# A change to a kernel

A Trainium2 kernel in raw Bass. Each change is traced through the code before it is run; then its result is given, and at the end why.

## The inputs

From the reference program:

~~~python
kernel_name = 'mk_xattn_ffn_d2_seqx_r8_c9b1b0'
~~~

The reference program's inputs, by name, type and shape:

~~~text
x: float32 [4, 512, 128]
ctx_768: float32 [4, 77, 96]
L0_xattn_Wq: float32 [128, 128]
L0_xattn_bq: float32 [128]
L0_xattn_Wk: float32 [96, 128]
L0_xattn_bk: float32 [128]
L0_xattn_Wv: float32 [96, 128]
L0_xattn_bv: float32 [128]
L0_xattn_Wo: float32 [128, 128]
L0_xattn_bo: float32 [128]
L0_ffn_Ws1: float32 [128, 64]
L0_ffn_Ws2: float32 [64, 128]
L0_ffn_W1: float32 [8, 128, 64]
L0_ffn_W2: float32 [8, 64, 128]
L0_ffn_Wr: float32 [128, 8]
L1_xattn_Wq: float32 [128, 128]
L1_xattn_bq: float32 [128]
L1_xattn_Wk: float32 [96, 128]
L1_xattn_bk: float32 [128]
L1_xattn_Wv: float32 [96, 128]
L1_xattn_bv: float32 [128]
L1_ffn_Ws: float32 [128, 8]
L1_ffn_bs: float32 [8]
L1_ffn_W1: float32 [8, 128, 512]
L1_ffn_b1: float32 [8, 512]
L1_ffn_W2: float32 [8, 512, 128]
L1_ffn_b2: float32 [8, 128]
~~~

## The kernel

This version passes the check below. Parts that the changes do not touch are left out, as marked.

~~~python
from contextlib import ExitStack
import numpy as np
import concourse.bass as bass
from concourse import mybir
F32 = mybir.dt.float32
BF16 = mybir.dt.bfloat16
F16 = mybir.dt.float16
I32 = mybir.dt.int32
U16 = mybir.dt.uint16
ALU = mybir.AluOpType
ACT = mybir.ActivationFunctionType
X = mybir.AxisListType.X
P = 128
B, T, D = 4, 512, 128
J = T // P
NT = B * J
NK, DC = 77, 96
H = 16
HD = D // H
HK = H * NK
G = 4
GH = H // G
# ... lines 23 to 27 left out
GD = GH * HD
E, F = 8, 512
FC = F // P
CAP = B * T // E
SH = CAP // P
# ... lines 33 to 44 left out
RK = P // E
# ... lines 46 to 51 left out
def constants():
    r = np.arange(P)
    ident = np.eye(P, dtype=np.float32)
# ... lines 55 to 62 left out
    same = r[:, None] // NT == r[None] // NT
    before = (same & (r[:, None] % NT < r[None] % NT)).astype(np.float32)
    ones = np.ones((P, P), np.float32)
    same = same.astype(np.float32)
# ... lines 67 to 76 left out
    level = (r[:, None] % RK + 1).astype(np.float32)
    return {"c_f32": np.concatenate([c32, own, part_mask, level], 1).copy(), "c_bf16": c16, "c_neg": neg16, "c_rows": crow,
            "c_bits": np.ascontiguousarray(cbits)}
def program(nc, a, out):
    NSTEP = BITS // FAST
    K = 1 << FAST
    with ExitStack() as ctx:
        def sb(name, shape, dt=F32):
            return ctx.enter_context(nc.sbuf_tensor(name, shape, dt))
        def sem(name):
            return ctx.enter_context(nc.semaphore(name))
        gather_rows = nc.dram_tensor("gather_rows", (B * T, ROW), F32).ap()
        psum = ctx.enter_context(nc.psum_tensor("psum", [P, 8, 512], F32))
        bank = [psum[:, i, :] for i in range(8)]
        NV = GC * GD
        c32 = sb("c32", [P, P + H + NV + SH + E + GH + 1])
        ident = c32[:, 0:P]
# ... lines 94 to 98 left out
        level = c32[:, P + H + NV + SH + E + GH:]
        c16 = sb("c16", [P, 5 * P + CAP], BF16)
        neg_head = sb("neg_head", [P, HK], BF16)
        ident16, prefix, before, ones16, same16 = (c16[:, i * P:(i + 1) * P] for i in range(5))
# ... lines 103 to 105 left out
        w_kv = sb("w_kv", [DC + 1, 4, D])
        w_q = sb("w_q", [P, 3, D])
        b_q = sb("b_q", [P, 2])
# ... lines 109 to 127 left out
        b_q4 = sb("b_q4", [P, G])
# ... lines 129 to 131 left out
        q_lo = sb("q_lo", [P, 2, T], F16)
        q_stack = sb("q_stack", [P, B, G, T], F16)
        v8 = sb("v8", [P, B, GC, G, GD])
        mrow = sb("mrow", [P, 2, J, H], BF16)
        mT = sb("mT", [P, 2, T], BF16)
        pT = sb("pT", [P, 2, CH, T])
        stats = sb("stats", [P, 4, J, 6])
        mv = sb("mv", [P, 5, J, 2])
        ve = sb("ve", [P, 5, J])
        rstd = sb("rstd", [P, 5, J])
# ... lines 142 to 144 left out
        xn = sb("xn", [P, J, D])
# ... lines 146 to 162 left out
        p1T = sb("p1T", [NK, T])
# ... lines 164 to 173 left out
        found, low, mark = search_state[:, 0:4], search_state[:, 4:5], search_state[:, 5:7]
# ... lines 175 to 195 left out
        scratch = xnT[:, 0, 0:E * NT]
        suspect16 = sb("suspect16", [P, 1], BF16)
# ... lines 198 to 203 stand in the diff
        def logits(ps):
            return ps[:, 0:J * E].rearrange("p (j e) -> p j e", j=J)
        v_ps = prep_ps[0:CW, 0:GC * D]
        mT_ps = prep_ps[0:H, 0:256].bitcast(BF16)
# ... lines 208 to 210 left out
        rank_ps = [(bank[0][:, 0:P], bank[0][:, P:2 * P]), (bank[1][:, 0:3 * P], bank[2][:, 0:3 * P]), (bank[3], bank[7])]
        row_ps = bank[4][:, 0:SH * E].rearrange("p (h e) -> p h e", h=SH)
# ... lines 213 to 219 stand in the diff
        rows_out = [sem(f"rows_out{b}") for b in range(B)]
        got_first, got = sem("got_first"), [sem(f"got{e}") for e in range(E)]
        consts_set, ctxT_ps_done, ctxT_done = sem("consts_set"), sem("ctxT_ps_done"), sem("ctxT_done")
        w_4_done = sem("w_4_done")
# ... lines 224 to 229 stand in the diff
        var_done = [sem(f"var_done{n}") for n in range(4)]
        rstd_done = [sem(f"rstd_done{n}") for n in range(4)]
        xn_done, row_done, centre_done = sem("xn_done"), sem("row_done"), sem("centre_done")
        xnT_ps_done = [sem(f"xnT_ps_done{n}") for n in range(4)]
        xnT_done = [sem(f"xnT_done{n}") for n in range(4)]
        q_ps_done = sem("q_ps_done")
        s_ps_done, max_done, mT_ps_done, mT_done = sem("s_ps_done"), sem("max_done"), sem("mT_ps_done"), sem("mT_done")
# ... lines 237 to 245 left out
        rep_done, spread_ps_done, spread_done, mark_done, act_count_done = (
            sem(n) for n in ("rep_done", "spread_ps_done", "spread_done", "mark_done", "act_count_done"))
# ... lines 248 to 255 left out
        dve_chain, pool_chain = sem("dve_chain"), sem("pool_chain")
        UNITS = B + 1
        halves = ((0, J // 2, (bank[2], bank[3]), bank[5]), (J // 2, J, (bank[0], bank[1]), bank[7]))
        def units(t):
# ... lines 260 to 265 stand in the diff
            return dram[b].rearrange("(p j) d -> p j d", j=J)
        PREFIX = (("fetch", 4), ("rstd0", 2), ("norm0", 1), ("turn0", 1), ("turned0", 1), ("query", 1), ("queried", 1), ("score", 3))
# ... lines 268 to 280 left out
        NAN_N, TILE_N = sum(n for _, n in NAN), sum(n for _, n in TILE)
# ... lines 282 to 284 left out
        class Turns:
            def __init__(self, eng, stages, name, at):
                self.eng, self.at, self.k = eng, at + sum(n for _, n in stages[:[m for m, _ in stages].index(name)]), 0
# ... lines 288 to 298 left out
        at = 0
# ... lines 300 to 357 left out
            go(); go.end(eng.tensor_tensor(spans["rstd"], spans["ve"], half_neg[:, 0:1], ALU.pow))
# ... lines 359 to 369 left out
                go(); go.end(eng.tensor_reduce(spans["one"][:, 0:1], w, X, ALU.min))
                go(); go.end(eng.tensor_tensor(finite, finite, spans["one"][:, 0:1], ALU.min))
# ... lines 372 to 384 left out
        def run_tile(eng, i):
# ... lines 386 to 431 left out
                go(); go.end(eng.tensor_reduce(spans["one"][:, 0:1], w1_, X, ALU.max))
                go(); go.end(eng.tensor_scalar(w1_, w1_, spans["one"][:, 0:1], None, ALU.subtract))
                go = stage("weigh1")
                go(); go.end(eng.tensor_reduce(spans["one"][:, 0:1], w1_, X, ALU.add))
                go(); go.end(eng.reciprocal(spans["one"][:, 0:1], spans["one"][:, 0:1]))
                go(); go.end(eng.tensor_scalar(w1_, w1_, spans["one"][:, 0:1], None, ALU.mult))
# ... lines 438 to 443 left out
                go(); go.end(eng.tensor_reduce(spans["one"][:, 0:1], spans["lg"], X, ALU.max))
                go(); go.end(eng.tensor_scalar(spans["lg"], spans["lg"], spans["one"][:, 0:1], None, ALU.subtract))
                go = stage("share")
                go(); go.end(eng.tensor_reduce(spans["one"][:, 0:1], spans["lg"], X, ALU.add))
# ... lines 448 to 490 left out
            if eng is nc.scalar:
# ... lines 492 to 497 left out
                for c in range(GC):
                    go(); go.end(eng.copy(wT[0:CW, c, :], bank[5 + c][0:CW, :]))
# ... lines 500 to 505 left out
                one("queried1", spans["q"], bank[1][:, 0:P], ACT.Identity, bias=b_q[:, 1:2])
# ... lines 507 to 519 left out
        def _(sp):
            sp.dma_start(x[:, 0:J, :], tokens(a["x"], 0)).then_inc(ld_x[0], 16)
# ... lines 522 to 528 stand in the diff
            for n, w in ((1, "L1_xattn_Wq"), (2, "L0_xattn_Wo")):
                sp.dma_start(w_q[:, n, :], a[w]).then_inc(ld_q, 16)
            sp.dma_start(b_q[:, 1:2], a["L1_xattn_bq"].rearrange("(d o) -> d o", o=1)).then_inc(ld_q, 16)
            sp.dma_start(bo_rows[:], a["L0_xattn_bo"].rearrange("(o d) -> o d", o=1).broadcast_to([P, D])).then_inc(ld_bo, 16)
            sp.dma_start(w_s1[:], a["L0_ffn_Ws1"]).then_inc(ld_ffn, 16)
            sp.dma_start(w_s2[:], a["L0_ffn_Ws2"]).then_inc(ld_ffn, 16)
            sp.dma_start(w_r[:, 0, :], a["L0_ffn_Wr"]).then_inc(ld_rt, 16)
            sp.dma_start(w_r[:, 1, :], a["L1_ffn_Ws"]).then_inc(ld_rt, 16)
            sp.dma_start(bs_rows[:], a["L1_ffn_bs"].rearrange("(o d) -> o d", o=1).broadcast_to([P, E])).then_inc(ld_rt, 16)
            sp.dma_start(tile_rows[:], a["c_rows"]).then_inc(ld_rc, 16)
# ... lines 539 to 546 stand in the diff
                        sp.dma_start(q_stack[r * GD:(r + 1) * GD, b, g, :],
                                     part[g * GD:(g + 1) * GD, b % 2, :]).then_inc(q_stack_done[b], 16)
            stack_queries(1)
            for ph in range(B + 2):
                if ph + 2 < B:
                    stack_queries(ph + 2)
                if ph == B - 1:
                    for e in range(E):
                        sp.dma_start(w1[:, e, :], a["L1_ffn_W1"][e]).then_inc(ld_w[e], 16)
                        sp.dma_start(w2[:, e, :, :], a["L1_ffn_W2"][e].rearrange("(c p) d -> p c d", p=P)).then_inc(ld_w[e], 16)
                t = ph - 2
                if 0 <= t:
                    sp.wait_ge(res3_done, last_unit(t))
                    sp.dma_start(tokens(out, t), res[:, t * J:(t + 1) * J, :]).then_inc(out_base, 16)
                    sp.wait_ge(row_done, last_unit(t))
                    sp.wait_ge(prob_done, last_unit(t))
                    sp.dma_start(gather_rows[t * T:(t + 1) * T, :].rearrange("(p j) n -> p j n", j=J),
                                 xrow[:, t % 2, :, :]).then_inc(rows_out[t], 16)
            sp.wait_ge(out_base, 16 * B)
            sp.wait_ge(flag_done, 1)
            with sp.If(sp.value_load(flag[0:1, 0:1], min_val=0, max_val=1) > 0):
                start_general(sp)
                with sp.Fori(0, NT) as i:
                    run_tile(sp, i)
                sp.wait_ge(turn, TURNS_ALL)
            sp.wait_ge(out_add, 16 * SH * E)
        @block.scalar
        def _(act):
            act.dma_start(ctx_in[:], a["ctx_768"].rearrange("b k c -> k b c")).then_inc(ld_ctx, 16)
# ... lines 576 to 598 stand in the diff
                for g in (2 * u, 2 * u + 1):
                    ins = nc.scalar.activation(q_stack[:, 0, g, :], q4_ps[:, g, :], ACT.Identity, bias=b_q4[:, g:g + 1])
                ins.then_inc(q4_hi_done, 1)
# ... lines 602 to 611 stand in the diff
                nc.scalar.activation(hid[:, cols], ps[1][0:F0, cols], ACT.Relu).then_inc(hid_done, 1)
                act.wait_ge(hid_done, u + 1)
                nc.scalar.activation(hid2[:, cols], hid[:, cols], ACT.Square).then_inc(hid2_done, 1)
            def weigh1(t, u, j0, j1):
                act.wait_ge(sub1_done, u + 1)
                for j in range(j0, j1):
                    ins = nc.scalar.activation(p1[:, j], p1[:, j], ACT.Exp, bias=m1[:, t % 2, j:j + 1], scale=-1.0,
                                               accum_out=den1[:, t % 2, j:j + 1])
                ins.then_inc(exp1_done, 1)
            def weights1_T(u, j0, j1, ps):
                cols = slice(j0 * P, j1 * P)
                act.wait_ge(p1T_ps_done, u + 1)
                nc.scalar.copy(p1T[:, cols], ps[0:NK, cols]).then_inc(p1T_done, 1)
# ... lines 625 to 627 left out
            def spread_out(t):
# ... lines 629 to 631 left out
                nc.scalar.copy(spread[:, t, :], spread_ps[t]).then_inc(spread_done, 1)
            for ph in range(B):
                b = ph
                for s in range(SLOTS):
                    t = ph - 2
                    if t >= 0 and s == 0:
                        copy_T(2, t, tail2_ps)
                    act.wait_ge(st_ps_done, b * CH + s + 1)
                    if b >= 2 and s == 0:
# ... lines 641 to 649 stand in the diff
                        nc.scalar.copy(k1T[:].rearrange("p b k -> p (b k)"), tail2_ps[:, 0:B * NK]).then_inc(once_done, 1)
                    if b == 0 and s == 5:
                        act.wait_ge(once_ps_done, 2)
                        nc.scalar.copy(v1[:].rearrange("p b k -> p (b k)"), tail2_ps[0:NK, :]).then_inc(once_done, 1)
# ... lines 654 to 657 left out
                    if b == 0 and s == 9:
                        act.wait_ge(once_ps_done, 4)
                        nc.scalar.copy(b1[:], tail2_ps[:, 0:E * FC]).then_inc(once_done, 1)
                    if b == 1 and s == 1:
                        act.wait_ge(once_ps_done, 5)
                        nc.scalar.copy(w_c[:], tail2_ps[:, 0:F0 + 2 * E])
                        nc.scalar.copy(wq1_T[:], tail2_ps[:, P:2 * P]).then_inc(once_done, 1)
# ... lines 665 to 673 left out
                    if t >= 0 and s == 6:
                        copy_T(1, t, tail1_ps[0])
# ... lines 676 to 682 left out
                    if t >= 0 and s == 9:
                        copy_T(3, t, tail2_ps)
# ... lines 685 to 713 left out
            for i in range(LEVELS):
                act.wait_ge(mark_done, i + 1)
                nc.scalar.activation(marks[:, 1, 0:T], spread[:, B - 2, :], ACT.Sign, bias=mark[:, i % 2:i % 2 + 1], scale=-1.0, accum_out=found[:, 2:3])
                nc.scalar.activation(marks[:, 1, T:2 * T], spread_ps[B - 1], ACT.Sign, bias=mark[:, i % 2:i % 2 + 1], scale=-1.0,
                                     accum_out=found[:, 3:4]).then_inc(act_count_done, 1)
            nc.scalar.activation(idle[:, 0:1], half_neg[:, 0:1], ACT.Gelu_apprx_tanh)
            def experts(again):
                for k, (e, h0, h1) in enumerate(GROUPS):
                    n, rows = again * NG + k, slice(h0 * P, h1 * P)
                    act.wait_ge(xinT_ps_done, n + 1)
                    nc.scalar.copy(xinT[:, k % 2, rows], bank[k % 2][:, rows]).then_inc(xinT_done, 1)
                    if n >= 2:
                        act.wait_ge(y_ps_done, n - 1)
                    for c in range(FC):
                        act.wait_ge(h_ps_done, n * FC + c + 1)
                        nc.scalar.activation(hg[:, k % 2, c, rows], bank[2 + c][:, rows], ACT.Gelu_apprx_tanh,
                                             bias=b1[:, e * FC + c:e * FC + c + 1]).then_inc(gelu_done, 1)
            def indices(again):
                act.wait_ge(own_base_done, again + 1)
                for e in range(E):
                    ins = nc.scalar.activation(cumx[:, e, :], pre[:], ACT.Identity, bias=own_base[:, e:e + 1], scale=own[:, e:e + 1])
                    if e + 1 in [e1 for _, e1 in INDEX_GROUPS]:
# ... lines 736 to 748 left out
        def _(pe):
            def warm_head(n):
# ... lines 751 to 756 stand in the diff
            def warm(n, b):
                for _ in range(n):
                    pe.matmul(bank[b][:, :], ident16, c16[:, 0:4 * P], start=True, stop=True)
            def warm_rows(n, b):
                for _ in range(n):
                    pe.matmul(bank[b][:, CAP:2 * CAP], ident16, c16[:, 0:2 * P], start=True, stop=True)
            def transposes(n, b, ps, j0=0, j1=J):
                src = xn if n == 0 else res[:, b * J:(b + 1) * J, :]
                for j in range(j0, j1):
                    ins = pe.transpose(ps[:, j * P:(j + 1) * P], src[:, j, :], ident)
                ins.then_inc(xnT_ps_done[n], 1)
            def prep_T(b):
# ... lines 769 to 777 stand in the diff
                pe.wait_ge(xnT_done[0], b + 1)
                pe.matmul(prep_ps[:, :], w_q[:, 0, :], xnT[:, 0, :], start=True, stop=True).then_inc(q_ps_done, 1)
# ... lines 780 to 786 stand in the diff
                    pe.wait_ge(k_stack_done, b + 1)
                for g in groups:
                    u = (b * J + j) * G + g
# ... lines 790 to 795 left out
                    pe.matmul(S_ps[u % 2][:, 0:GK], q_stack[:, b, g, j * P:(j + 1) * P],
                              k_stack[:, b, g].rearrange("p h k -> p (h k)"), start=True, stop=True).then_inc(s_ps_done, 1)
# ... lines 798 to 805 stand in the diff
                    ins.then_inc(mT_ps_done, 1)
            def values(b):
                for c in range(GC):
                    o = c * CW % NK
                    ins = pe.matmul(v_ps[:, c * D:(c + 1) * D], ctxT[:, b, o:o + CW], w_kv[:, 1, :], start=True, stop=True)
                ins.then_inc(v_ps_done, 1)
            def scores_T(b, s):
                if s == 0:
                    pe.wait_ge(mT_done, b + 1)
                if b * CH + s >= 2:
                    pe.wait_ge(exp_done, b * CH + s - 1)
                c, g = s // G, s % G
                n, o = chunk_rows(c), c * CW
                pe.matmul(ST_ps[s % 2][0:n, :], k_stack[:, b, g].rearrange("p h k -> p (h k)")[:, o:o + n], q_stack[:, b, g, :],
                          start=True, stop=False)
                pe.matmul(ST_ps[s % 2][0:n, :], neg_head[:, g * GK + o:g * GK + o + n], mT[:, b % 2, :], start=False,
                          stop=True).then_inc(st_ps_done, 1)
            def attend(b, c):
                pe.wait_ge(exp_done, b * CH + (c + 1) * G)
                if c == 0:
                    pe.wait_ge(v8_done, b + 1)
# ... lines 827 to 831 left out
                for to, of in ((O_ps, None), (den_ps, value_mask)):
                    for g in range(G):
                        lhsT = v8[0:n, b, c, g, :] if of is None else of[0:n, c, :]
                        ins = pe.matmul(to[g * GD:(g + 1) * GD, :], lhsT, pT[0:n, b % 2, c * G + g, :], start=(c == 0),
                                        stop=(c == GC - 1), tile_position=(0, g * GD))
# ... lines 837 to 877 left out
            def weights1_T(u, j0, j1, ps):
                pe.wait_ge(exp1_done, u + 1)
                for j in range(j0, j1):
                    ins = pe.transpose(ps[0:NK, j * P:(j + 1) * P], p1[:, j, :], ident)
                ins.then_inc(p1T_ps_done, 1)
            def attend1(t, u, j0, j1, ps):
                pe.wait_ge(p1T_done, u + 1)
                for j in range(j0, j1):
                    ins = pe.matmul(ps[:, j * P:(j + 1) * P], p1T[:, j * P:(j + 1) * P], v1[:, t, :], start=True, stop=True)
                ins.then_inc(o1_ps_done, 1)
            def route1(u, j0, j1, ps):
                pe.wait_ge(xnT_done[3], u + 1)
# ... lines 890 to 907 stand in the diff
                ins = pe.matmul(q4_ps[:, g, :], w_q4[:, g].rearrange("p r d -> p (r d)"), xnT[:, 0, :], start=True, stop=True)
                if g % 2:
                    ins.then_inc(q4_ps_done, 1)
            for j in range(J):
                scores(0, j)
                if j == 0:
                    prep_T(1)
# ... lines 915 to 918 left out
                if j >= 2:
                    maxima_T(0, j - 2)
            maxima_T(0, J - 2)
            pe.wait_ge(ld_neg, 16)
            warm_head(3)
            for ph in range(B):
                b = ph
                for s in range(SLOTS):
                    if s == 0:
                        maxima_T(b, J - 1)
# ... lines 929 to 931 left out
                    t = ph - 1
# ... lines 933 to 941 stand in the diff
                            pe.wait_ge(once_done, 6)
# ... lines 943 to 956 stand in the diff
                    if b == 0 and s == 5:
                        pe.wait_ge(once_done, 1)
                        for c in range(B):
                            ins = pe.matmul(tail2_ps[0:NK, c * D:(c + 1) * D], ctxT[:, c, 0:NK], w_kv[:, 3, :], start=True, stop=True)
                        ins.then_inc(once_ps_done, 1)
                    if b == 0 and s == 7:
                        pe.wait_ge(once_done, 2)
                        pe.matmul(tail2_ps[:, 0:B * NK], w_kv[:, 0, :], ctxT[:, :, 0:NK], start=True, stop=True).then_inc(once_ps_done, 1)
                    if b == 0 and s == 9:
                        pe.wait_ge(once_done, 3)
                        pe.wait_ge(ld_b1, 16)
                        pe.transpose(tail2_ps[:, 0:E * FC], b1_rows[:], ident[0:E * FC, 0:E * FC]).then_inc(once_ps_done, 1)
# ... lines 969 to 985 left out
                    if t >= 0 and s == 5:
                        if ph == B - 1:
                            warm(4, 1)
# ... lines 989 to 1053 left out
            def search():
                for i in range(LEVELS):
# ... lines 1056 to 1060 left out
                    if i == 0:
                        pe.transpose(bank[7][:, 0:P], prob[:].rearrange("p e t -> p (e t)"), ident).then_inc(probT_ps_done, 1)
            def threshold():
                pe.transpose(bank[7][:, 0:P], prob[:].rearrange("p e t -> p (e t)"), ident).then_inc(probT_ps_done, 1)
# ... lines 1065 to 1155 left out
        def _(dve):
# ... lines 1157 to 1183 left out
            def add_shared(t, u, j0, j1, ps):
                dve.wait_ge(ffn_ps_done, u + 1)
                dve.wait_ge(rstd_done[1], u + 1)
# ... lines 1187 to 1193 left out
            def scale1(t, u, j0, j1, ps):
                dve.wait_ge(s1_ps_done, u + 1)
                dve.wait_ge(rstd_done[2], u + 1)
# ... lines 1197 to 1218 left out
            def scale2(t, u, j0, j1, ps):
                dve.wait_ge(lg1_ps_done, u + 1)
                dve.wait_ge(rstd_done[3], u + 1)
                l, m = lg[:, t % 2, j0:j1], lm[:, t % 2, j0:j1]
                for j in range(j0, j1):
                    ins = dve.scalar_tensor_tensor(lg[:, t % 2, j], logits(ps)[:, j, :], rstd[:, moments(3, t), j:j + 1], bs_rows[:],
# ... lines 1225 to 1227 left out
                dve.tensor_tensor(l, l, m.unsqueeze(2).broadcast_to([P, j1 - j0, E]), ALU.subtract).then_inc(sub2_done, 1)
            def share(t, u, j0, j1):
# ... lines 1230 to 1233 left out
                if t == B - 1:
                    dve.wait_ge(spread_ps_done, B - 1)
                    shape = [P, j1 - j0, E, RK]
                    dve.tensor_tensor(rep_rows[:, j0:j1], l.unsqueeze(3).broadcast_to(shape),
                                      m.unsqueeze(2).unsqueeze(3).broadcast_to(shape), ALU.mult).then_inc(rep_done, 1)
            def share_rows(t, u, j0, j1):
# ... lines 1240 to 1242 left out
                dve.tensor_tensor(xrow[:, t % 2, js, D:ROW], lg[:, t % 2, js], lm[:, t % 2, js].unsqueeze(2).broadcast_to([P, j1 - j0, E]),
# ... lines 1244 to 1246 left out
            def ln0_stats(b):
                dve.wait_ge(ld_x[b], 16)
                ln_stats(0, b, x[:, b * J:(b + 1) * J, :])
            def ln0_apply(b):
                if b >= 1:
                    dve.wait_ge(xnT_ps_done[0], b)
                dve.wait_ge(rstd_done[0], b + 1)
                for j in range(J):
                    ins = dve.tensor_scalar(xn[:, j, :], x[:, b * J + j, :], mv[:, 0, j, 0:1], rstd[:, 0, j:j + 1], ALU.subtract, ALU.mult)
                ins.then_inc(xn_done, 1)
# ... lines 1257 to 1263 stand in the diff
                for g in groups:
                    u = (b * J + j) * G + g
                    dve.wait_ge(s_ps_done, u + 1)
                    dve.tensor_reduce(mrow[:, b % 2, j, g * GH:(g + 1) * GH], S_ps[u % 2][:, 0:GK].rearrange("p (h k) -> p h k", h=GH),
                                      X, ALU.max).then_inc(max_done, 1)
            def maxima_out(b):
                dve.wait_ge(mT_ps_done, b + 1)
                dve.tensor_copy(mT[0:H, b % 2, :], mT_ps).then_inc(mT_done, 1)
                dve.tensor_reduce(reach[:, b:b + 1], mrow[:, b % 2].rearrange("p j h -> p (j h)"), X, ALU.max,
                                  apply_absolute_value=True)
            def values_out(b):
                dve.wait_ge(v_ps_done, b + 1)
                for c in range(GC):
                    ins = dve.tensor_tensor(v8[0:CW, b, c], v_ps[:, c * D:(c + 1) * D].rearrange("p (g d) -> p g d", g=G),
                                            value_mask[0:CW, c, :].unsqueeze(1).broadcast_to([CW, G, GD]), ALU.mult)
                ins.then_inc(v8_done, 1)
            def normalise(b, u, j0, j1):
                dve.wait_ge(o_ps_done, b + 1)
                cols = slice(j0 * P, j1 * P)
# ... lines 1283 to 1292 stand in the diff
                dve.tensor_copy(w_k4[:], w_kv[:, 0, :].rearrange("p (g d) -> p g d", g=G).unsqueeze(2).broadcast_to([DC + 1, G, 4, GD])
                                ).then_inc(w_4_done, 1)
                ln0_apply(0)
                dve.wait_ge(ld_q0, 16)
# ... lines 1297 to 1308 stand in the diff
                        part = k_parts[r * GD:(r + 1) * GD, 2 * u:2 * u + 2].rearrange("p g b k -> p g (b k)")
# ... lines 1310 to 1343 stand in the diff
                        if b == 0 and s == 6:
                            dve.wait_ge(ld_q, 48)
                            dve.tensor_scalar(bq_rows[:], ident, 0.0, b_q[:, 1:2], ALU.mult, ALU.add)
                            dve.tensor_scalar(centre[:], ident, 1.0 / P, None, ALU.subtract).then_inc(centre_done, 1)
# ... lines 1348 to 1408 left out
                def search():
                    dve.wait_ge(spread_done, B // 2)
                    for i in range(LEVELS):
# ... lines 1412 to 1425 left out
                        if i + 1 < LEVELS:
                            dve.scalar_tensor_tensor(after, level_ps, width, after, ALU.mult, ALU.add).then_inc(mark_done, 1)
# ... lines 1428 to 1446 left out
                def indices(again):
# ... lines 1448 to 1453 left out
                    dve.scalar_tensor_tensor(onehot[:], slots16, base[:, 0:1], past[:], ALU.is_ge, ALU.subtract).then_inc(onehot_done, 1)
# ... lines 1455 to 1550 left out
        def _(pool):
# ... lines 1552 to 1556 left out
            def ln_rstd(n, t, u, j0=0, j1=J):
                js, m = slice(j0, j1), moments(n, t)
                pool.wait_ge(var_done[n], u + 1)
                settle(nc.gpsimd.tensor_scalar(ve[:, m, js], mv[:, m, js, 1], EPS, None, ALU.add))
                if n == 1:
                    nc.gpsimd.tensor_tensor(gain1[:, t * J + j0:t * J + j1], ve[:, m, js], one_neg[:, js], ALU.pow).then_inc(rstd_done[n], 1)
                else:
                    nc.gpsimd.tensor_tensor(rstd[:, m, js], ve[:, m, js], half_neg[:, js], ALU.pow).then_inc(rstd_done[n], 1)
            def rows(t, u, j0=0, j1=J):
                pool.wait_ge(rstd_done[3], u + 1)
# ... lines 1567 to 1569 left out
                for j in range(j0, j1):
                    ins = nc.gpsimd.tensor_scalar(xrow[:, t % 2, j, 0:D], res[:, t * J + j, :], mv[:, m, j, 0:1], rstd[:, m, j:j + 1],
                                                  ALU.subtract, ALU.mult)
                ins.then_inc(row_done, 1)
            def stack_keys(b):
                nc.gpsimd.tensor_tensor(k_stack[:, b], k_parts[:, :, b, :].unsqueeze(2).broadcast_to([P, G, GH, NK]),
                                        part_mask.unsqueeze(1).unsqueeze(3).broadcast_to([P, G, GH, NK]), ALU.mult).then_inc(k_stack_done, 1)
            def residual(b):
                nc.gpsimd.tensor_tensor(res[:, b * J:(b + 1) * J, :], x[:, b * J:(b + 1) * J, :],
                                        bo_rows[:].unsqueeze(1).broadcast_to([P, J, D]), ALU.add).then_inc(res0_done, 1)
            def repeat_share(t):
# ... lines 1581 to 1583 left out
                else:
                    pool.wait_ge(spread_ps_done, t)
                nc.gpsimd.tensor_copy(rep_rows, xrow[:, t % 2, :, D:ROW].unsqueeze(3).broadcast_to([P, J, E, RK])).then_inc(rep_done, 1)
            pool.wait_ge(half_set, 1)
            ln_rstd(0, 0, 0)
            ln_rstd(0, 1, 1)
# ... lines 1590 to 1600 stand in the diff
                if ph + 1 < B:
                    residual(ph + 1)
                    if ph >= 1:
                        stack_keys(ph + 1)
# ... lines 1605 to 1615 left out
            (ua, a0, a1, _, _), (ub, b0, b1_, _, _) = units(B - 1)
# ... lines 1617 to 1687 left out
~~~

## The check

Each version is built for the chip and then run in the instruction-level simulator with its race detector on. The run must end, and the outputs must be finite and agree with the reference within bounds. A version can fail by a data race, a semaphore race, a deadlock, NaN or inf, wrong values, a read of memory that it has not written, or a refusal by the build. The simulator fills memory that was never written with NaN and refuses most reads of bytes that still belong to an earlier tile.

## Change 1, to the kernel above

~~~diff
--- before.py
+++ after.py
@@ -198,6 +198,7 @@
         flag = sb("flag", [1, 1], I32)
         hg = pT[:, 1, 0:4, :].rearrange("p a t -> p (a t)").rearrange("p (u c n) -> p u c n", u=2, c=FC)
         y = pT[:, 1, 4:8, :].rearrange("p a t -> p (a t)").rearrange("p (e s n) -> p e s n", e=E, s=SH)
+        bq_parts = p1T[0:1, :].rearrange("o (g r d) -> o g r d", g=G, r=4)
         S_ps, ST_ps = bank[0:2], bank[2:4]
         flag_ps = bank[7][0:1, 511:512]
         tail2_ps, tail1_ps, prep_ps = bank[4], bank[5:7], bank[7]
@@ -213,7 +214,7 @@
         k4_ps, q4_ps = psum[:, 0:G, 0:B * NK], psum[:, G:2 * G, :]
         ld_x = [sem(f"ld_x{b}") for b in range(B)]
         ld_ctx, ld_c32, ld_c16, ld_kv, ld_q, ld_bo = (sem(n) for n in ("ld_ctx", "ld_c32", "ld_c16", "ld_kv", "ld_q", "ld_bo"))
-        ld_neg, ld_k, ld_q0, ld_bq = sem("ld_neg"), sem("ld_k"), sem("ld_q0"), sem("ld_bq")
+        ld_neg, ld_k, ld_q0, ld_bq, ld_bq4, bq_ps_done = (sem(n) for n in ("ld_neg", "ld_k", "ld_q0", "ld_bq", "ld_bq4", "bq_ps_done"))
         ld_ffn, ld_rt, ld_rc, ld_b1, ld_b2 = (sem(n) for n in ("ld_ffn", "ld_rt", "ld_rc", "ld_b1", "ld_b2"))
         ld_w = [sem(f"ld_w{e}") for e in range(E)]
         out_base, out_add = sem("out_base"), sem("out_add")
@@ -224,6 +225,7 @@
         k4_ps_done, k_hi_done, k_lo_done, k_stack_done = (sem(n) for n in ("k4_ps_done", "k_hi_done", "k_lo_done", "k_stack_done"))
         q4_ps_done, q4_hi_done, q4_lo_done, b_q4_done = (sem(n) for n in ("q4_ps_done", "q4_hi_done", "q4_lo_done", "b_q4_done"))
         q_hi_done, q_lo_done = sem("q_hi_done"), sem("q_lo_done")
+        q_stack_low = sem("q_stack_low")
         q_stack_done = [sem(f"q_stack_done{b}") for b in range(B)]
         v_ps_done, v8_done = sem("v_ps_done"), sem("v8_done")
         once_ps_done, once_done = sem("once_ps_done"), sem("once_done")
@@ -260,6 +262,14 @@
             return [(t, 0, J, tail1_ps, tail2_ps)] if t < B - 1 else [(t + k, *half) for k, half in enumerate(halves)]
         def moments(n, t):
             return n if n < 3 else 3 + t % 2
+        def stacked(eng, b):
+            eng.wait_ge(q_stack_done[b], 192 if b == 1 else 256)
+            if b == 1:
+                eng.wait_ge(q_stack_low, 64)
+        def prep_slot(b):
+            return 4 if b == 0 else 1
+        def values_slot(b):
+            return 2 if b == 0 else 3
         def last_unit(t):
             return t + len(units(t))
         def tokens(dram, b):
@@ -522,7 +532,7 @@
             sp.dma_start(w_q[:, 0, :], a["L0_xattn_Wq"]).then_inc(ld_q0, 16)
             sp.dma_start(x[:, J:2 * J, :], tokens(a["x"], 1)).then_inc(ld_x[1], 16)
             sp.dma_start(c16[:].bitcast(U16), a["c_bf16"]).then_inc(ld_c16, 16)
-            sp.wait_ge(consts_set, 2)
+            sp.wait_ge(consts_set, 3)
             sp.dma_start(neg_head[0:H, :].bitcast(U16), a["c_neg"]).then_inc(ld_neg, 16)
             for b in range(2, B):
                 sp.dma_start(x[:, b * J:(b + 1) * J, :], tokens(a["x"], b)).then_inc(ld_x[b], 16)
@@ -539,8 +549,13 @@
             sp.dma_start(bit_steps[:], a["c_bits"]).then_inc(ld_rc, 16)
             sp.dma_start(b1_rows[:], a["L1_ffn_b1"].rearrange("e (c p) -> (e c) p", p=P)).then_inc(ld_b1, 16)
             sp.dma_start(b2_rows[:], a["L1_ffn_b2"].rearrange("(o e) d -> o e d", o=1).broadcast_to([P, E, D])).then_inc(ld_b2, 16)
+            for n, (w, bias) in enumerate((("L0_xattn_Wv", "L0_xattn_bv"), ("L1_xattn_Wk", "L1_xattn_bk"), ("L1_xattn_Wv", "L1_xattn_bv"))):
+                sp.dma_start(w_kv[0:DC, n + 1, :], a[w]).then_inc(ld_kv, 16)
+                sp.dma_start(w_kv[DC:DC + 1, n + 1, :], a[bias].rearrange("(o d) -> o d", o=1)).then_inc(ld_kv, 16)
             def stack_queries(b):
                 for r, (part, split) in enumerate(((q_hi, q_hi_done), (q_hi, q_hi_done), (q_lo, q_lo_done), (q_lo, q_lo_done))):
+                    if b == 1 and r >= 2:
+                        continue
                     if r % 2 == 0:
                         sp.wait_ge(split, b)
                     for g in range(G):
@@ -576,23 +591,27 @@
             act.dma_start(c32[:], a["c_f32"]).then_inc(ld_c32, 16)
             act.dma_start(w_kv[0:DC, 0, :], a["L0_xattn_Wk"]).then_inc(ld_k, 16)
             act.dma_start(w_kv[DC:DC + 1, 0, :], a["L0_xattn_bk"].rearrange("(o d) -> o d", o=1)).then_inc(ld_k, 16)
+            act.dma_start(bq_parts.rearrange("o g r d -> o g (r d)"), a["L0_xattn_bq"].rearrange("(o g d) -> o g d", o=1, g=G).unsqueeze(2).broadcast_to([1, G, 4, GD])
+                          ).then_inc(ld_bq4, 16)
             act.dma_start(b_q[:, 0:1], a["L0_xattn_bq"].rearrange("(d o) -> d o", o=1)).then_inc(ld_bq, 16)
             def copy_T(n, u, ps, j0=0, j1=J):
                 cols = slice(j0 * P, j1 * P)
                 act.wait_ge(xnT_ps_done[n], u + 1)
                 nc.scalar.copy(xnT[:, n, cols], ps[:, cols]).then_inc(xnT_done[n], 1)
             act.wait_ge(ctxT_ps_done, 1)
-            act.wait_ge(consts_set, 1)
+            act.wait_ge(consts_set, 2)
             for o in range(0, WINDOW, NK):
                 n = min(NK, WINDOW - o)
                 ins = nc.scalar.copy(ctxT[0:DC, :, o:o + n],
                                      tail1_ps[1][0:DC, 0:B * NK].rearrange("p (b k) -> p b k", b=B)[:, :, 0:n])
             ins.then_inc(ctxT_done, 1)
-            copy_T(0, 0, prep_ps)
             for u in range(2):
                 act.wait_ge(k4_ps_done, u + 1)
                 nc.scalar.activation(k_parts[:, 2 * u:2 * u + 2].rearrange("p g b k -> p g (b k)"), k4_ps[:, 2 * u:2 * u + 2, :], ACT.Copy,
                                      scale=float(HD) ** -0.5).then_inc(k_hi_done, 1)
+            act.wait_ge(bq_ps_done, 1)
+            nc.scalar.copy(b_q4[:], bank[5][:, 0:G]).then_inc(b_q4_done, 1)
+            copy_T(0, 0, prep_ps)
             act.wait_ge(b_q4_done, 1)
             for u in range(2):
                 act.wait_ge(q4_ps_done, u + 1)
@@ -602,10 +621,14 @@
             def q_high(b):
                 act.wait_ge(q_ps_done, b)
                 if b >= 3:
-                    act.wait_ge(q_stack_done[b - 2], 256)
+                    stacked(act, b - 2)
                 nc.scalar.activation(q_hi[:, b % 2, :], prep_ps[:, :], ACT.Identity, bias=b_q[:, 0:1]).then_inc(q_hi_done, 1)
             copy_T(0, 1, prep_ps)
+            act.wait_ge(ld_bq, 16)
             q_high(1)
+            act.wait_ge(q_lo_done, 1)
+            for g in range(G):
+                act.dma_start(q_stack[2 * GD:3 * GD, 1, g, :], q_lo[g * GD:(g + 1) * GD, 1, :]).then_inc(q_stack_done[1], 16)
             def hidden(t, u, j0, j1, ps):
                 cols = slice(j0 * P, j1 * P)
                 act.wait_ge(hid_ps_done, u + 1)
@@ -641,9 +664,9 @@
                         act.wait_ge(o_ps_done, b - 1)
                     n = chunk_rows(s // G)
                     nc.scalar.activation(pT[0:n, b % 2, s, :], ST_ps[s % 2][0:n, :], ACT.Exp).then_inc(exp_done, 1)
-                    if b + 2 < B and s == 1:
+                    if b + 2 < B and s == prep_slot(b):
                         copy_T(0, b + 2, prep_ps)
-                    if b + 2 < B and s == 2:
+                    if b + 2 < B and s == prep_slot(b) + 1:
                         q_high(b + 2)
                     if b == 0 and s == 3:
                         act.wait_ge(once_ps_done, 1)
@@ -751,6 +774,9 @@
                 src = k_parts[:].rearrange("p g b k -> p (g b k)")
                 for _ in range(n):
                     pe.matmul(bank[2][:, :], src[:, 0:P], src[:, 0:4 * P], start=True, stop=True)
+            def warm_early(n, b):
+                for _ in range(n):
+                    pe.matmul(bank[b][:, :], mT[:, 0, 0:P], mT[:, 0, :], start=True, stop=True)
             def warm_prep(n):
                 for _ in range(n):
                     pe.matmul(prep_ps[:, 2 * P:4 * P], ident16, c16[:, 0:2 * P], start=True, stop=True)
@@ -769,9 +795,10 @@
                 pe.wait_ge(xn_done, b + 1)
                 if b == 1:
                     pe.wait_ge(q4_lo_done, 2)
-                if b >= 2:
+                if b == 2:
+                    pe.wait_ge(v8_done, 1)
+                if b >= 3:
                     pe.wait_ge(mT_done, b - 1)
-                if b >= 3:
                     pe.wait_ge(v8_done, b - 2)
                 transposes(0, b, prep_ps)
             def prep_q(b):
@@ -780,7 +807,7 @@
             def scores(b, j, groups=range(G)):
                 if j == 0 and groups[0] == 0:
                     if b >= 1:
-                        pe.wait_ge(q_stack_done[b], 256)
+                        stacked(pe, b)
                     if b == 0:
                         pe.wait_ge(k_lo_done, 2)
                         warm_head(10)
@@ -798,8 +825,8 @@
             def maxima_T(b, j):
                 pe.wait_ge(max_done, G * (b * J + j + 1))
                 if j == 0:
-                    if b == 0:
-                        pe.wait_ge(q_lo_done, 1)
+                    if b <= 1:
+                        pe.wait_ge(q_lo_done, b + 1)
                     pe.wait_ge(v8_done, b)
                 ins = pe.transpose(mT_ps[:, j * P:(j + 1) * P], mrow[:, b % 2, j, :], ident16)
                 if j == J - 1:
@@ -890,18 +917,25 @@
                 for j in range(j0, j1):
                     ins = pe.matmul(logits(ps)[:, j, :], xnT[:, 3, j * P:(j + 1) * P], w_c[:, F0 + E:F0 + 2 * E], start=True, stop=True)
                 ins.then_inc(lg1_ps_done, 1)
+            pe.wait_ge(consts_set, 1)
+            warm_early(7, 2)
             pe.wait_ge(ld_ctx, 16)
             pe.wait_ge(ld_c32, 16)
             for b in range(B):
                 ins = pe.transpose(tail1_ps[1][0:DC, b * NK:(b + 1) * NK], ctx_in[:, b, :], ident[0:NK, 0:NK])
             ins.then_inc(ctxT_ps_done, 1)
-            prep_T(0)
+            warm_early(4, 2)
             pe.wait_ge(ctxT_done, 1)
             pe.wait_ge(w_4_done, 1)
             for g in range(G):
                 ins = pe.matmul(k4_ps[:, g, :], w_k4[:, g].rearrange("p r d -> p (r d)"), ctxT[:, :, 0:NK], start=True, stop=True)
                 if g % 2:
                     ins.then_inc(k4_ps_done, 1)
+            pe.wait_ge(ld_bq4, 16)
+            for g in range(G):
+                ins = pe.matmul(bank[5][:, g:g + 1], bq_parts[:, g].rearrange("o r d -> o (r d)"), ident[0:1, 0:1], start=True, stop=True)
+            ins.then_inc(bq_ps_done, 1)
+            prep_T(0)
             pe.wait_ge(xnT_done[0], 1)
             pe.wait_ge(w_4_done, 2)
             for g in range(G):
@@ -933,9 +967,9 @@
                     if t >= 0 and s < GC - 1:
                         attend(t, s + 1)
                     scores_T(b, s)
-                    if b + 2 < B and s == 1:
+                    if b + 2 < B and s == prep_slot(b):
                         prep_T(b + 2)
-                    if b + 2 < B and s == 2:
+                    if b + 2 < B and s == prep_slot(b) + 1:
                         prep_q(b + 2)
                     if b + 1 < B:
                         if b == 1 and s == 4:
@@ -943,14 +977,18 @@
                             warm(5, 4)
                         if s >= 4:
                             scores(b + 1, (s - 4) // 2, range((s % 2) * 2, (s % 2) * 2 + 2))
-                        if s in (6, 8, 10):
+                        if b == 0 and s == 8:
+                            maxima_T(1, 0)
+                        if s in (6, 8, 10) and (b, s) != (0, 6):
                             maxima_T(b + 1, s // 2 - 3)
-                    if s == 3:
-                        if b + 2 < B:
-                            warm(4, 0)
-                        pe.wait_ge(q_lo_done, min(b + 2, B - 1))
+                    if s == values_slot(b):
                         if b == 0:
+                            pe.wait_ge(mT_done, 1)
                             pe.wait_ge(ld_kv, 96)
+                        else:
+                            if b + 2 < B:
+                                warm(4, 0)
+                            pe.wait_ge(q_lo_done, min(b + 2, B - 1))
                         values(b)
                     if b == 0 and s == 3:
                         pe.matmul(tail2_ps[:, 0:B * NK], w_kv[:, 2, :], ctxT[:, :, 0:NK], start=True, stop=True).then_inc(once_ps_done, 1)
@@ -1257,7 +1295,7 @@
             def q_low(b):
                 dve.wait_ge(q_hi_done, b)
                 if b >= 3:
-                    dve.wait_ge(q_stack_done[b - 2], 256)
+                    stacked(dve, b - 2)
                 dve.scalar_tensor_tensor(q_lo[:, b % 2, :], prep_ps[:, :], b_q[:, 0:1], q_hi[:, b % 2, :], ALU.add,
                                          ALU.subtract).then_inc(q_lo_done, 1)
             def maxima(b, j, groups=range(G)):
@@ -1283,10 +1321,10 @@
                 settle(dve.reciprocal(rden[:, cols], den_ps[:, cols]))
                 dve.tensor_tensor(attT[:, cols], O_ps[:, cols], rden[:, cols], ALU.mult).then_inc(attT_done, 1)
             with nc.allow_low_precision("a shift of the exponent that numerator and denominator share"):
+                dve.memset(mT[:], 0.0).then_inc(consts_set, 1)
                 dve.memset(one_neg[:], -1.0)
                 dve.memset(half_neg[:], -0.5).then_inc(half_set, 1)
                 dve.memset(ctxT[DC:DC + 1, :, :], 1.0).then_inc(consts_set, 1)
-                dve.memset(mT[:], 0.0)
                 dve.memset(neg_head[:], 0.0).then_inc(consts_set, 1)
                 ln0_stats(0)
                 dve.wait_ge(ld_k, 32)
@@ -1297,12 +1335,6 @@
                 dve.tensor_copy(w_q4[:], w_q[:, 0, :].rearrange("p (g d) -> p g d", g=G).unsqueeze(2).broadcast_to([P, G, 4, GD])
                                 ).then_inc(w_4_done, 1)
                 ln0_stats(1)
-                dve.wait_ge(ld_bq, 16)
-                for g in range(G):
-                    for r in range(4):
-                        ins = dve.tensor_copy(b_q4[r * GD:(r + 1) * GD, g:g + 1], b_q[g * GD:(g + 1) * GD, 0:1])
-                ins.then_inc(b_q4_done, 1)
-                ln0_apply(1)
                 for u in range(2):
                     dve.wait_ge(k_hi_done, u + 1)
                     for r in (1, 3):
@@ -1310,34 +1342,37 @@
                         ins = dve.scalar_tensor_tensor(part, k4_ps[r * GD:(r + 1) * GD, 2 * u:2 * u + 2, :], float(HD) ** -0.5, part,
                                                        ALU.mult, ALU.subtract)
                     ins.then_inc(k_lo_done, 1)
+                dve.wait_ge(b_q4_done, 1)
                 for u in range(2):
                     dve.wait_ge(q4_hi_done, u + 1)
                     for g in (2 * u, 2 * u + 1):
                         part = q_stack[2 * GD:, 0, g, :]
                         ins = dve.scalar_tensor_tensor(part, q4_ps[2 * GD:, g, :], b_q4[2 * GD:, g:g + 1], part, ALU.add, ALU.subtract)
                     ins.then_inc(q4_lo_done, 1)
-                dve.wait_ge(ld_c32, 16)
-                dve.memset(low, 0.0)
-                dve.tensor_scalar(mark[:, 0:1], level, 1.0 / RK, None, ALU.mult).then_inc(mark_done, 1)
                 maxima(0, 0)
-                ln0_stats(2)
                 maxima(0, 1)
+                maxima(0, 2)
                 q_low(1)
-                maxima(0, 2)
-                ln0_apply(2)
                 maxima(0, 3)
                 for ph in range(B):
                     b = ph
                     for s in range(SLOTS):
                         if s == 0:
                             maxima_out(b)
+                            if b == 0:
+                                ln0_stats(2)
+                                dve.wait_ge(ld_c32, 16)
+                                dve.memset(low, 0.0)
+                                dve.tensor_scalar(mark[:, 0:1], level, 1.0 / RK, None, ALU.mult).then_inc(mark_done, 1)
                         if b + 1 < B and s >= 4:
                             maxima(b + 1, (s - 4) // 2, range((s % 2) * 2, (s % 2) * 2 + 2))
-                        if b + 2 < B and s == 2:
+                        if b + 2 < B and s == prep_slot(b) + 1:
                             q_low(b + 2)
-                        if s == 4:
+                        if s == values_slot(b) + 1:
                             values_out(b)
-                        if b + 3 < B and s == 3:
+                        if b == 0 and s == 3:
+                            ln0_apply(2)
+                        if b + 3 < B and s == 6:
                             ln0_stats(b + 3)
                         if b + 3 < B and s == 10:
                             ln0_apply(b + 3)
@@ -1590,11 +1625,16 @@
             pool.wait_ge(k_lo_done, 2)
             pool.wait_ge(ld_c32, 16)
             stack_keys(0)
-            for n, (w, bias) in enumerate((("L0_xattn_Wv", "L0_xattn_bv"), ("L1_xattn_Wk", "L1_xattn_bk"), ("L1_xattn_Wv", "L1_xattn_bv"))):
-                pool.dma_start(w_kv[0:DC, n + 1, :], a[w]).then_inc(ld_kv, 16)
-                pool.dma_start(w_kv[DC:DC + 1, n + 1, :], a[bias].rearrange("(o d) -> o d", o=1)).then_inc(ld_kv, 16)
+            pool.wait_ge(xnT_ps_done[0], 1)
+            pool.wait_ge(rstd_done[0], 2)
+            for j in range(J):
+                ins = nc.gpsimd.tensor_scalar(xn[:, j, :], x[:, J + j, :], mv[:, 0, j, 0:1], rstd[:, 0, j:j + 1], ALU.subtract, ALU.mult)
+            ins.then_inc(xn_done, 1)
+            stack_keys(1)
+            pool.wait_ge(q_lo_done, 1)
+            for g in range(G):
+                pool.dma_start(q_stack[3 * GD:, 1, g, :], q_lo[g * GD:(g + 1) * GD, 1, :]).then_inc(q_stack_low, 16)
             ln_rstd(0, 2, 2)
-            stack_keys(1)
             pool.wait_ge(ld_bo, 16)
             residual(0)
             for ph in range(B):
~~~

### Trace

1. Hunks in order.
- `bq_parts` views `p1T[0:1,:]` as [1,4,4,32]. New semaphores: `ld_bq4`, `bq_ps_done`, `q_stack_low`. New helpers: `stacked`, `prep_slot`, `values_slot`.
- SP: `consts_set` wait becomes 3. The six `ld_kv` loads move here from Pool. `stack_queries(1)` issues only r=0,1.
- ACT: bias load into `bq_parts`; `consts_set` 2; `k_hi` before `copy_T(0,0)`; `b_q4` copied from bank 5; `ld_bq` wait; four `q_lo` DMAs.
- ACT/PE/DVE: for b=0, prep goes to slots 4 and 5, and values to slot 2.
- PE: `warm_early` on bank 2, bias matmuls in bank 5, later `prep_T(0)`, changed waits in `prep_T` and `maxima_T`.
- DVE: `mT` memset first. The `b_q4` copies and `ln0_apply(1)` are gone. `q_low(1)`, stats and the mark setup move.
- Pool: normalises batch 1 and sends `q_lo` to the last quarter of `q_stack`.

2. `consts_set`: DVE increments in the order `mT`=1, `ctxT` row 96=2, `neg_head`=3. PE waits 1 and reads `mT[:,0]`; ACT waits 2 before `ctxT_done`; SP waits 3 before loading `neg_head`. Each waiter gets its buffer. `warm_early` writes bank 2, which nothing has read yet, and `k4_ps` overwrites it later on the same PE queue. The first later write of `mT` follows `mT_ps_done` 1, well after those reads.

3. Bias path. The source is [4,32] widened to [1,4,4,32]: 512 elements. The destination is `o g (r d)`, [1,4,128]: 512 elements in the same g, r, d order. The ranks differ. Does the build refuse that? The printed DMAs otherwise match in shape, and the Trainium skill does not say that both sides need the same rank; the bytes are well defined, so this stays a residual risk.
The matmul has K=1, `bq_parts[:, g]` as [1,128] and `ident[0:1,0:1]`=1, so column g gets bias[g*32+d] at partition r*32+d. That is what the removed copies produced. `ident` is covered by `ld_c32`, the bytes by `ld_bq4` 16.

4. Bank 5 reuse: `q4_ps` group 1 is bank 5. PE waits `xnT_done[0]` 1, which comes from `copy_T(0,0)`, issued on ACT after the `b_q4` copy; the Trainium skill gives ScalarE strict FIFO order. The same wait covers bank 7 for group 3, and bank 6 was drained before `ctxT_done`. Four `start=True` matmuls in one bank clear bits, not data, and none accumulates. `p1T` is next written in the later `weights1_T`, behind `p1T_ps_done`.

5. Start-up cycle check. PE: ctxT transposes, k4, bq, `prep_T(0)`. ACT: ctxT, k_hi, b_q4, `copy_T(0,0)`. DVE: w_k4, `ln0_apply(0)`, w_q4, `ln0_stats(1)`, k_lo, then `b_q4_done`. Nothing waits backwards. The removed DVE `ld_bq` wait also protected `b_q` in `q_low`. ACT now waits `ld_bq` before `q_high(1)`, and DVE waits `q_hi_done` 1, so the load stays ordered.

6. Pool's batch 1 normalisation reads `mv[:,0]`, `rstd[:,0]`, `x[:,J+j]` and writes `xn`. `rstd_done[0]` 2 follows `var_done[0]` 2, which follows DVE's wait on `ld_x[1]`. `xnT_ps_done[0]` 1 frees `xn`. The operands are all SBUF.
Can DVE's `ln0_stats(2)` overwrite `mv[:,0]` under Pool? It now stands after `maxima_out(0)`, which needs `mT_ps_done` 1. PE issues that transpose after `prep_T(1)`, which waits `xn_done` 2, Pool's increment. So Pool has finished.
`xn_done` goes 1 by DVE, 2 by Pool, 3 by DVE; each is separated by `xnT_ps_done[0]` 1 and 2, so no wait can be met by the wrong engine.

7. Query stack, b=1. SP: 8 DMAs = 128 for r=0,1. ACT: 4 = 64 at partitions 64–95. Together 192, the wait's value. Pool: 4 = 64 at 96–127 on `q_stack_low`. Each waits for the full count, as the Trainium skill's DMA page requires. `q_lo[:,1]` is rewritten by `q_low(3)` behind `stacked(dve, 1)`, both semaphores; `q_hi[:,1]` likewise. Batches 2 and 3 keep 16 DMAs = 256.

8. Does ACT's wait on `q_lo_done` 1 deadlock? DVE reaches `q_low(1)` after `maxima(0,2)`, needing `scores(0,2)` and `q_hi_done` 1. `prep_q(1)` is in left-out lines. The former code needed `q_low(1)` before `maxima(0,2)`, and group 2 of `scores(0,2)` reuses an S bank, which hints that `prep_q(1)` is early. `maxima_T(0,0)` waits `q_lo_done` 1 after `scores(0,2)` has been issued. ACT has already issued `copy_T(0,1)` and `q_high(1)`. No cycle shows.

9. Bank 7 through b=0. `mT_ps` is read by `maxima_out(0)`. PE s=2 waits `mT_done` 1, `ld_kv` 96, then `values(0)`. DVE s=3 reads it: `v8_done` 1. DVE then `ln0_apply(2)`: `xnT_ps_done[0]` 2 is met, `rstd_done[0]` 3 comes from Pool after its DMAs. PE s=4: `prep_T(2)` waits `xn_done` 3 and `v8_done` 1. ACT s=4 copies; PE s=5 `prep_q(2)`; ACT `q_high(2)`; DVE s=5 `q_low(2)` after maxima groups 2,3. PE s=8: `maxima_T(1,0)` waits `max_done` 20, `q_lo_done` 2, `v8_done` 1. Then `maxima_T(1,1)` at 8, (1,2) at 10, (1,3) at s=0 of b=1. All four columns are covered once.

10. b=1: `prep_T(3)` at s=1 waits `mT_done` 2 and `v8_done` 1; `q_low(3)` at s=2; `values(1)` at s=3 waits `q_lo_done` 3; `values_out(1)` at s=4; `maxima_T(2,0)` at s=6 waits `v8_done` 2. b=2,3: values at 3, out at 4, with `mT_done` b+1 already waited by `scores_T(b,0)`.
`ln0_stats(3)` at b=0, s=6 follows `ln0_apply(2)` at s=3 on DVE, and `ln0_apply(3)` at s=10 needs `xnT_ps_done[0]` 3 from s=4. Had the stats stayed at s=3 after the apply, nothing would change either.

11. Other moves. `w_kv` slots 1–3 are loaded from SP before its first blocking `q_hi_done` wait, so `ld_kv` 96 is reachable; the once matmul at s=3 follows the s=2 wait. The moved mark setup keeps its `ld_c32` wait and is first needed after the phases. `stack_keys(1)` stays after `k_lo_done` 2, so `k_stack_done` reaches 2. No SBUF is added. Calls of `warm_prep` are left out and remain undecided.

12. Weighing: no printed line breaks an order, and counts 192, 64, 96 and 3 agree. The riskiest new access is Pool's read of `mv[:,0]` beside `ln0_stats(2)`, closed by `pe.wait_ge(xn_done, b + 1)` before the transposes behind `mT_ps_done`. The remaining doubt is the unequal DMA ranks, a possible refusal. The forecast is a pass.

Verdict before the run: it passes the check (chance of passing: 77 in 100).

### Result

The version passed the check. It also gave the right result on a Trainium2 chip.

## Why change 1 passed

A near version failed with a data race:

~~~text
RaceCondition: Serialization hazard (Pool instruction with Q7 core 2 writing SBUF partitions 32-47 then Pool instruction with Q7 core 0 writing SBUF partitions 32-47): the earlier instruction is Pool instruction #7 and engine Pool is only synchronized with Pool instructions through #6 when the current instruction issues; two Q7 cores both reading, or both writing, the same 16 SBUF partitions at the same time can corrupt data and hang the Pool engine (seen on trn2 hardware). Make the Pool engine wait for the earlier instruction's completion before it issues the current one.
Earlier instruction:
[cut]
~~~

From that version to this one (the hunks that bear on the fault; 7 others are left out):

~~~diff
--- before.py
+++ after.py
@@ -199,4 +199,5 @@
         hg = pT[:, 1, 0:4, :].rearrange("p a t -> p (a t)").rearrange("p (u c n) -> p u c n", u=2, c=FC)
         y = pT[:, 1, 4:8, :].rearrange("p a t -> p (a t)").rearrange("p (e s n) -> p e s n", e=E, s=SH)
+        bq_parts = p1T[0:1, :].rearrange("o (g r d) -> o g r d", g=G, r=4)
         S_ps, ST_ps = bank[0:2], bank[2:4]
         flag_ps = bank[7][0:1, 511:512]
@@ -586,4 +592,6 @@
             act.dma_start(w_kv[0:DC, 0, :], a["L0_xattn_Wk"]).then_inc(ld_k, 16)
             act.dma_start(w_kv[DC:DC + 1, 0, :], a["L0_xattn_bk"].rearrange("(o d) -> o d", o=1)).then_inc(ld_k, 16)
+            act.dma_start(bq_parts.rearrange("o g r d -> o g (r d)"), a["L0_xattn_bq"].rearrange("(o g d) -> o g d", o=1, g=G).unsqueeze(2).broadcast_to([1, G, 4, GD])
+                          ).then_inc(ld_bq4, 16)
             act.dma_start(b_q[:, 0:1], a["L0_xattn_bq"].rearrange("(d o) -> d o", o=1)).then_inc(ld_bq, 16)
             def copy_T(n, u, ps, j0=0, j1=J):
@@ -602,4 +610,6 @@
                 nc.scalar.activation(k_parts[:, 2 * u:2 * u + 2].rearrange("p g b k -> p g (b k)"), k4_ps[:, 2 * u:2 * u + 2, :], ACT.Copy,
                                      scale=float(HD) ** -0.5).then_inc(k_hi_done, 1)
+            act.wait_ge(bq_ps_done, 1)
+            nc.scalar.copy(b_q4[:], bank[5][:, 0:G]).then_inc(b_q4_done, 1)
             copy_T(0, 0, prep_ps)
             act.wait_ge(b_q4_done, 1)
@@ -921,4 +932,8 @@
                 if g % 2:
                     ins.then_inc(k4_ps_done, 1)
+            pe.wait_ge(ld_bq4, 16)
+            for g in range(G):
+                ins = pe.matmul(bank[5][:, g:g + 1], bq_parts[:, g].rearrange("o r d -> o (r d)"), ident[0:1, 0:1], start=True, stop=True)
+            ins.then_inc(bq_ps_done, 1)
             prep_T(0)
             pe.wait_ge(xnT_done[0], 1)
@@ -1328,4 +1343,5 @@
                                                        ALU.mult, ALU.subtract)
                     ins.then_inc(k_lo_done, 1)
+                dve.wait_ge(b_q4_done, 1)
                 for u in range(2):
                     dve.wait_ge(q4_hi_done, u + 1)
@@ -1606,9 +1622,4 @@
             pool.wait_ge(half_set, 1)
             ln_rstd(0, 0, 0)
-            pool.wait_ge(ld_bq, 16)
-            for g in range(G):
-                for r in range(4):
-                    ins = nc.gpsimd.tensor_copy(b_q4[r * GD:(r + 1) * GD, g:g + 1], b_q[g * GD:(g + 1) * GD, 0:1])
-            ins.then_inc(b_q4_done, 1)
             ln_rstd(0, 1, 1)
             pool.wait_ge(k_lo_done, 2)
~~~

The easiest place to break was how `b_q4` is filled. The near version did it on Pool: `nc.gpsimd.tensor_copy(b_q4[r * GD:(r + 1) * GD, g:g + 1], ...)`, with starts at partitions 0, 32, 64 and 96.

The rule comes from the message: two Q7 cores must not both write the same 16 partitions unless Pool waits for the earlier instruction. Cores count from the operand's start, so the copy with r=1 has core 0 on partitions 32-47. A full-width instruction has core 2 there. The full-width instruction is likely the `pow` of `ln_rstd(0, 0, 0)` just before. The message is cut before it names the two instructions. The `ld_bq` wait between them waits for a load, not for Pool's own instruction.

This version has no such copies. `bq_parts` is loaded after repeating each group's 32 values four times, PE multiplies it by `ident[0:1, 0:1]` into `bank[5][:, g:g + 1]`, and ACT runs `nc.scalar.copy(b_q4[:], bank[5][:, 0:G])`. DVE reads behind `dve.wait_ge(b_q4_done, 1)`. The Pool normalisation writes `xn[:, j, :]` over all 128 partitions, so each core keeps the same 16 partitions as in the full-width instructions around it.

The trace in hindsight. The forecast was right. Steps 3 and 4 decided it for the bias path: 512 elements on each side, values at partition r*32+d, and bank 5 drained before `q4_ps` reuses it. The trace never tested which Q7 core serves which partitions. Step 6 closed the new Pool instruction with "The operands are all SBUF", which leaves out the hazard the near run shows. So its reasons cover the ordering but not this risk. Step 12's doubt about unequal DMA ranks is settled: the build accepted the load and the values were right. Step 8's place for `prep_q(1)` rested on left-out lines; the passing run shows no deadlock there.

To carry over. When small per-partition copies are moved onto Pool, compare each operand's start partition with those of all earlier Pool instructions whose completion Pool has not waited for.
